# A change to a kernel

A Trainium2 kernel in Tile for eight cores. Each change is traced through the code before it is run; then its result is given, and at the end why.

## The inputs

From the reference program:

~~~python
kernel_name = 'mk_adj_seq_d2_adj_r2_edc3fb'
~~~

The reference program's inputs, by name, type and shape, before any split over the cores:

~~~text
x: bfloat16 [64, 128, 256]
adj: bfloat16 [64, 128, 128]
L0_gnn_Wq: bfloat16 [256, 256]
L0_gnn_bq: bfloat16 [256]
L0_gnn_Wk: bfloat16 [256, 256]
L0_gnn_bk: bfloat16 [256]
L0_gnn_Wv: bfloat16 [256, 256]
L0_gnn_bv: bfloat16 [256]
L0_gnn_Wo: bfloat16 [256, 256]
L0_gnn_bo: bfloat16 [256]
L0_gnn_g1: bfloat16 [256]
L0_gnn_b1: bfloat16 [256]
L0_gnn_g2: bfloat16 [256]
L0_gnn_b2: bfloat16 [256]
L0_gnn_Wf1: bfloat16 [256, 1024]
L0_gnn_bf1: bfloat16 [1024]
L0_gnn_Wf2: bfloat16 [1024, 256]
L0_gnn_bf2: bfloat16 [256]
L1_gnn_W1: bfloat16 [256, 256]
L1_gnn_a_src1: bfloat16 [8, 32]
L1_gnn_a_dst1: bfloat16 [8, 32]
L1_gnn_g1: bfloat16 [256]
L1_gnn_b1: bfloat16 [256]
L1_gnn_W2: bfloat16 [256, 256]
L1_gnn_a_src2: bfloat16 [1, 256]
L1_gnn_a_dst2: bfloat16 [1, 256]
L1_gnn_g2: bfloat16 [256]
L1_gnn_b2: bfloat16 [256]
~~~

## The kernel

This version passes the check below. Parts that the changes do not touch are left out, as marked.

~~~python
import math
import concourse.bass as bass
import concourse.tile as tile
from concourse import mybir
from concourse.libnrt import PhysicalAddress
from concourse.masks import make_identity
from concourse.replica_groups import get_dma_mask_from_physical, logical_to_physical_core_id
from concourse.kernels.custom_comms.operand import get_peer_info
BF = mybir.dt.bfloat16
F32 = mybir.dt.float32
AF = mybir.ActivationFunctionType
OP = mybir.AluOpType
AX = mybir.AxisListType
ET = mybir.EngineType
EIGHT = ("core_a", "core_b", "hbm")
G = 8
NP = 4
D = 256
H = 8
HD = 32
INV = 1.0 / math.sqrt(HD)
C0 = 0.0
C1 = 0.0
def input_shard_spec():
    return {"x": (EIGHT, None, None), "adj": (EIGHT, None, None)}
def kernel(tc, ins, outs):
# ... lines 27 to 29 left out
    with ExitStack() as ctx:
        ctx.enter_context(nc.allow_low_precision(reason="bf16 activations"))
        ctx.enter_context(nc.allow_non_contiguous_dma(reason="small"))
        cst = ctx.enter_context(tc.tile_pool(name="cst", bufs=1))
        wk = ctx.enter_context(tc.tile_pool(name="wk", bufs=2))
        w4 = ctx.enter_context(tc.tile_pool(name="w4", bufs=4))
        sm = ctx.enter_context(tc.tile_pool(name="sm", bufs=8))
        ps = ctx.enter_context(tc.tile_pool(name="ps", bufs=8, space=bass.MemoryType.PSUM))
        dr = ctx.enter_context(tc.tile_pool(name="dr", bufs=4, space=bass.MemoryType.DRAM))
        def mm():
            return ps.tile([128, 512], F32, name="mm")
        def mmb():
            return ps.tile([128, 1024], BF, name="mm")
        cur = {"load": None, "insts": []}
        NS = mybir.DependencyInfo(mybir.DependencyClass.NoSync, mybir.DependencyReason.DATA)
        def phase(table, after=()):
            ld = nc.scalar.preload_act_table_set(table)
            for i in cur["insts"] + list(after):
                tc.add_manual_dep(ld.ins, i.ins.name, NS, reason="table phase")
            cur["load"], cur["insts"] = ld, []
        def act(**kw):
            i = nc.scalar.activation(**kw)
            if kw["func"] in (AF.Exp, AF.Ln, AF.Gelu):
                tc.add_manual_dep(i.ins, cur["load"].ins.name, NS, reason="table phase")
                cur["insts"].append(i)
            return i
        EXPS, GELU = "natural_log_exp_and_others", "gelu_and_others"
        phase(EXPS)
        res = cst.tile([128, 2, NP * 512], BF, name="res")
        xs = cst.tile([128, G, D], BF, name="xs")
        adjs = cst.tile([128, G, 128], BF, name="adjs")
# ... lines 61 to 66 left out
        for i, ns in enumerate(vecs):
            t = cst.tile([32, 128], BF, name=f"prm{i}")
# ... lines 69 to 75 left out
        def vload(names):
            for n in names:
                i, r = divmod(row[n], 32)
                k = 8 if n == "L0_gnn_bf1" else 2
                nc.scalar.dma_start(out=prms[i][r:r + k, :], in_=ins[n].rearrange("(c p) -> c p", p=128))
        def wload(n, cols, kt=2):
            t = cst.tile([128, kt, cols], BF, name="w_" + n)
            nc.sync.dma_start(out=t[:], in_=ins[n].rearrange("(k p) n -> p k n", p=128))
            return t
# ... lines 85 to 92 left out
        rows = cst.tile([1, 6, 256], BF, name="rows")
# ... lines 94 to 98 left out
        w1x = cst.tile([128, 2, 264], BF, name="w1x")
        nc.sync.dma_start(out=w1x[:, :, 0:256], in_=ins["L1_gnn_W1"].rearrange("(k p) n -> p k n", p=128))
        w2x = cst.tile([128, 2, 257], BF, name="w2x")
        nc.sync.dma_start(out=w2x[:, :, 0:256], in_=ins["L1_gnn_W2"].rearrange("(k p) n -> p k n", p=128))
        nc.sync.dma_start(out=rows[:, 2, :], in_=ins["L1_gnn_a_src1"].rearrange("h k -> (h k)").unsqueeze(0))
        nc.sync.dma_start(out=rows[:, 3, :], in_=ins["L1_gnn_a_dst1"].rearrange("h k -> (h k)").unsqueeze(0))
        nc.sync.dma_start(out=rows[:, 4, :], in_=ins["L1_gnn_a_src2"][:])
        nc.sync.dma_start(out=rows[:, 5, :], in_=ins["L1_gnn_a_dst2"][:])
        ident = cst.tile([128, 128], BF, name="ident")
        make_identity(nc, ident[:])
        ones = cst.tile([128, 128], BF, name="ones")
        nc.gpsimd.memset(ones[:], 1.0)
        eps0 = cst.tile([128, 1], F32, name="eps0")
        nc.gpsimd.memset(eps0[:], 1e-5)
        eps1 = cst.tile([128, 1], F32, name="eps1")
        nc.gpsimd.memset(eps1[:], 1e-6)
        cm0 = cst.tile([128, 1], F32, name="cm0")
        nc.gpsimd.memset(cm0[:], C0 - 1.0)
        cm1 = cst.tile([128, 1], F32, name="cm1")
        nc.gpsimd.memset(cm1[:], C1)
        pc = cst.tile([128, 64], F32, name="pc")
        def col(n, c):
            return pc[:, row[n] + c:row[n] + c + 1]
        def ln_stats(src, n, eps, act=act):
            st = sm.tile([128, n, 6], F32, name="lnst")
            mv = sm.tile([128, n, 2], F32, name="lnmv")
            for i, a in enumerate(src):
                nc.vector.bn_stats(out=st[:, i, :], in_=a)
            for i in range(n):
                nc.vector.bn_aggr(out=mv[:, i, :], in_=st[:, i, :])
            rs = sm.tile([128, n], F32, name="lnrs")
            act(out=rs[:], in_=mv[:, :, 1], func=AF.Ln, bias=eps[:], scale=1.0)
            act(out=rs[:], in_=rs[:], func=AF.Exp, scale=-0.5)
            nm = sm.tile([128, n], F32, name="lnnm")
            nc.vector.scalar_tensor_tensor(out=nm[:], in0=mv[:, :, 0], scalar=-1.0, in1=rs[:], op0=OP.mult, op1=OP.mult)
            return rs, nm
        def ln_steps(src, n, eps):
            st = sm.tile([128, n, 6], F32, name="lnst")
            mv = sm.tile([128, n, 2], F32, name="lnmv")
            yield "V", 0.41 * n
            for i, a in enumerate(src):
                nc.vector.bn_stats(out=st[:, i, :], in_=a)
            for i in range(n):
                nc.vector.bn_aggr(out=mv[:, i, :], in_=st[:, i, :])
            yield "A", 0.45
            rs = sm.tile([128, n], F32, name="lnrs")
            act(out=rs[:], in_=mv[:, :, 1], func=AF.Ln, bias=eps[:], scale=1.0)
            act(out=rs[:], in_=rs[:], func=AF.Exp, scale=-0.5)
            yield "V", 0.08
            nm = sm.tile([128, n], F32, name="lnnm")
            nc.vector.scalar_tensor_tensor(out=nm[:], in0=mv[:, :, 0], scalar=-1.0, in1=rs[:], op0=OP.mult, op1=OP.mult)
            return rs, nm
        def ln_newton(src, n, eps):
            st = sm.tile([128, n, 6], F32, name="lnst")
            mv = sm.tile([128, n, 2], F32, name="lnmv")
            yield "V", 0.41 * n
            for i, a in enumerate(src):
                nc.vector.bn_stats(out=st[:, i, :], in_=a)
            for i in range(n):
                nc.vector.bn_aggr(out=mv[:, i, :], in_=st[:, i, :])
            h = sm.tile([128, n], F32, name="lnh")
            y = sm.tile([128, n], F32, name="lnrs")
            t = sm.tile([128, n], F32, name="lnt")
            nm = sm.tile([128, n], F32, name="lnnm")
            I32 = mybir.dt.int32
            yield "V", 0.07
            nc.vector.tensor_scalar(out=h[:], in0=mv[:, :, 1], scalar1=eps, scalar2=0.5, op0=OP.add, op1=OP.mult)
            yield "V", 0.07
            nc.vector.tensor_scalar(out=y[:].bitcast(I32), in0=h[:].bitcast(I32), scalar1=-0.5, scalar2=float(0x5F3759DF - (1 << 22)), op0=OP.mult, op1=OP.add)
            for _ in range(2):
                yield "V", 0.07
                nc.vector.tensor_tensor(out=t[:], in0=y[:], in1=y[:], op=OP.mult)
                yield "V", 0.07
                nc.vector.tensor_tensor(out=t[:], in0=t[:], in1=h[:], op=OP.mult)
                yield "V", 0.07
                nc.vector.scalar_tensor_tensor(out=y[:], in0=t[:], scalar=-1.5, in1=y[:], op0=OP.add, op1=OP.mult)
            yield "V", 0.08
            nc.vector.scalar_tensor_tensor(out=nm[:], in0=mv[:, :, 0], scalar=-1.0, in1=y[:], op0=OP.mult, op1=OP.mult)
            return y, nm
        def norm_steps(dst, src, rs, nm, n, e):
            for i in range(n):
                yield e, 0.26 if e == "V" else 0.53
                normalize(nc.vector if e == "V" else nc.gpsimd, dst[:, i, :], src(i), rs, nm, i)
        def tr_steps(dst, xn, n, gname, bname, engs):
            pt = []
            last = []
            for c in range(2):
                p_ = yield ("P", 0.11 * n) + (((last[0],),) if last else ())
                if not pt:
                    pt.append(mmb())
                v = pt[0][:].rearrange("p (c t) -> p c t", c=2)
                for i in range(n):
                    nc.tensor.transpose(v[:, c, i * 128:(i + 1) * 128], xn[:, i, c * 128:(c + 1) * 128], ident[:])
                last.append(p_)
            out = []
            for c in range(2):
                o_ = yield ("A" if engs[c] == "a" else "V", (0.32 if engs[c] == "v" else 0.45) if n == 2 else (0.45 if engs[c] == "v" else 0.6), (last[c],))
                affine(engs[c], dst[:, c, :], v[:, c, 0:n * 128], col(gname, c), col(bname, c))
                out.append(o_)
            return out
        def normalize(eng, dst, src, rs, nm, i):
            eng.tensor_scalar(out=dst, in0=src, scalar1=rs[:, i:i + 1], scalar2=nm[:, i:i + 1], op0=OP.mult, op1=OP.add)
        def transpose_affine(dst, xn, n, gname, bname, engs):
            pt = mmb()
            v = pt[:].rearrange("p (c t) -> p c t", c=2)
            for c in range(2):
                for i in range(n):
                    nc.tensor.transpose(v[:, c, i * 128:(i + 1) * 128], xn[:, i, c * 128:(c + 1) * 128], ident[:])
            for c in range(2):
                affine(engs[c], dst[:, c, :], v[:, c, 0:n * 128], col(gname, c), col(bname, c))
        def affine(e, dst, src, sc, bi):
            if e == "a":
                act(out=dst, in_=src, func=AF.Identity, bias=bi, scale=sc if sc is not None else 1.0)
            elif sc is None:
                nc.vector.tensor_scalar(out=dst, in0=src, scalar1=bi, scalar2=None, op0=OP.add)
            else:
                nc.vector.tensor_scalar(out=dst, in0=src, scalar1=sc, scalar2=bi, op0=OP.mult, op1=OP.add)
        def pcols(i):
            ptp = mmb()
            nc.tensor.transpose(ptp[:, 0:32], prms[i][:], ident[0:32, 0:32])
            nc.vector.tensor_copy(out=pc[:, 32 * i:32 * i + 32], in_=ptp[:, 0:32])
        pcols(0)
        qT = cst.tile([128, 2, 1024], BF, name="qT")
        kT = cst.tile([128, 2, 1024], BF, name="kT")
        V = cst.tile([128, G, H, 33], BF, name="V")
        nc.gpsimd.memset(V[:, :, :, 32:33], 1.0)
        m0 = cst.tile([128, G, 128], BF, name="m0")
        m1 = cst.tile([128, G, 128], BF, name="m1")
        bor = cst.tile([128, 256], BF, name="bor")
        bfr = cst.tile([128, 256], BF, name="bfr")
        def l0_proj(q):
            gs = range(4 * q, 4 * q + 4)
            rs, nm = yield from ln_steps([xs[:, g, :] for g in gs], 4, eps0)
            xn = wk.tile([128, 4, D], BF, name="xn")
            yield from norm_steps(xn, lambda i: xs[:, gs[i], :], rs, nm, 4, "V")
            nT = wk.tile([128, 2, 512], BF, name="nT")
# ... lines 235 to 253 left out
        def masks():
# ... lines 255 to 259 left out
            ew = w4.tile([128, 2, G, 128], BF, name="R")
# ... lines 261 to 269 left out
        def rowbias():
            bvB = cst.tile([128, 2, 128], BF, name="bvB")
# ... lines 272 to 284 left out
        def resid(p):
            yield "G", 1.1
            nc.gpsimd.tensor_tensor(out=xb[:, 2 * p:2 * p + 2], in0=xs[:, 2 * p:2 * p + 2], in1=bor[:].unsqueeze(1).to_broadcast([128, 2, D]), op=OP.add)
        rD = cst.tile([128, G, H], F32, name="rD")
        xb = xs
        hid = cst.tile([128, G, D], BF, name="hid")
        hb = hid
        attn = cst.tile([128, G, D], BF, name="attn")
        attT = cst.tile([128, 2, 1024], BF, name="attT")
        Es = {}
        def l0_sc(p):
            g0 = 2 * p
            E = w4.tile([128, 2, 2, 2, 2, 128], BF, name="R")
# ... lines 298 to 312 left out
        def l0_attn(p):
            g0 = 2 * p
            E = Es.pop(p)
# ... lines 316 to 335 left out
            for c in range(2):
                for j in range(2):
                    nc.tensor.transpose(v[:, c, j * 128:(j + 1) * 128], attn[:, g0 + j, c * 128:(c + 1) * 128], ident[:])
            yield ATTT, 0.33 if ATTT == "V" else 0.48
            if ATTT == "V":
                nc.vector.tensor_copy(out=attT[:, :, g0 * 128:(g0 + 2) * 128], in_=v[:, :, 0:256])
            else:
                act(out=attT[:, :, g0 * 128:(g0 + 2) * 128], in_=v[:, :, 0:256], func=AF.Copy)
            yield "P", 0.85
            o = mm()
# ... lines 346 to 348 left out
            yield "V", 0.6
            nc.vector.tensor_tensor(out=hid[:, g0:g0 + 2, :], in0=o[:].rearrange("p (g d) -> p g d", g=2), in1=xb[:, g0:g0 + 2, :], op=OP.add)
        h2T = cst.tile([128, 2, 1024], BF, name="h2T")
        def ffn_ln(p):
            g0 = 2 * p
            hs_ = [hid[:, g0 + j, :] for j in range(2)]
            rs, nm = yield from (ln_newton(hs_, 2, 1e-5) if p in NEWT2 else ln_steps(hs_, 2, eps0))
            xn = w4.tile([128, 2, D], BF, name="xn2")
            yield from norm_steps(xn, lambda j: hid[:, g0 + j, :], rs, nm, 2, NORM2[p])
            yield from tr_steps(h2T[:, :, g0 * 128:(g0 + 2) * 128], xn, 2, "L0_gnn_g2", "L0_gnn_b2", "va")
        def ffn_bias(p):
            g0 = 2 * p
            yield "G", 1.1
            nc.gpsimd.tensor_tensor(out=hb[:, g0:g0 + 2, :], in0=hid[:, g0:g0 + 2, :], in1=bfr[:].unsqueeze(1).to_broadcast([128, 2, D]), op=OP.add)
        gT = cst.tile([128, 8, 1024], BF, name="gT")
        def ffn_up(q):
            sl = slice(512 * q, 512 * q + 512)
            for c in range(8):
                p_ = yield "P", 0.75, ()
                u = mm()
                for k in range(2):
                    nc.tensor.matmul(u[:], lhsT=wf1[:, k, c * 128:(c + 1) * 128], rhs=h2T[:, k, sl], start=k == 0, stop=k == 1)
                yield "A", 0.58, (p_,)
                act(out=gT[:, c, sl], in_=u[:], func=AF.Gelu, bias=pc[:, row["bf1"] + c:row["bf1"] + c + 1])
        x3 = hid
        def ffn_down(p):
            g0 = 2 * p
            for j in range(2):
                for cc_ in range(0, 8, 4):
                    p_ = yield "P", 0.65, ()
                    if j == 0 and cc_ == 0:
                        o = mm()
                    for c in range(cc_, cc_ + 4):
                        nc.tensor.matmul(o[:, j * 256:(j + 1) * 256], lhsT=gT[:, c, (g0 + j) * 128:(g0 + j + 1) * 128], rhs=wf2[:, c, :], start=c == 0, stop=c == 7)
            yield "V", 0.6, (p_,)
            nc.vector.tensor_tensor(out=x3[:, g0:g0 + 2, :], in0=o[:].rearrange("p (g d) -> p g d", g=2), in1=hb[:, g0:g0 + 2, :], op=OP.add)
        ws2 = cst.tile([128, 2, 128], BF, name="ws2")
        wst = cst.tile([128, 2, 48], BF, name="wst")
        nc.gpsimd.memset(wst[:], 0.0)
        blk = cst.tile([48, 8, 128], BF, name="blk")
        sel = cst.tile([48, 8, 128], BF, name="sel")
# ... lines 390 to 392 left out
        abs_ = cst.tile([128, 4, 256], BF, name="abs")
        def l1_weights():
# ... lines 395 to 400 left out
            tmp = w4.tile([128, 4, 2, 256], BF, name="R")
            red = cst.tile([128, 2, 2, 8], F32, name="wred")
            red2 = cst.tile([128, 2, 2], F32, name="wred2")
# ... lines 404 to 413 left out
            yield "G", 0.5
            nc.gpsimd.tensor_copy(out=w1x[:, :, 256:264], in_=red[:, 1])
            for o in (0, 32):
                nc.gpsimd.tensor_copy(out=wst[:, :, o:o + 8], in_=red[:, 1])
                nc.gpsimd.tensor_copy(out=wst[:, :, o + 8:o + 16], in_=red[:, 0])
            yield "G", 0.5
            nc.gpsimd.tensor_copy(out=w2x[:, :, 256:257], in_=red2[:, 1].unsqueeze(2))
            for k in range(2):
                nc.gpsimd.tensor_copy(out=ws2[:, k, :], in_=red2[:, 0, k:k + 1].to_broadcast([128, 128]))
        H1 = cst.tile([128, G, H, 33], BF, name="H1")
        H2 = cst.tile([128, G, 257], BF, name="H2")
        x4 = attn
        snd = [cst.tile([128, 512], BF, name=f"snd{p}") for p in range(NP)]
        rts = {}
        nT3 = {}
        def l1_a0(p):
            g0 = 2 * p
            xs_ = [x3[:, g0 + j, :] for j in range(2)]
            rs, nm = yield from (ln_newton(xs_, 2, 1e-6) if p in NEWT3 else ln_steps(xs_, 2, eps1))
            xn = w4.tile([128, 2, D], BF, name="xn3")
            yield from norm_steps(xn, lambda j: x3[:, g0 + j, :], rs, nm, 2, NORM3[p])
            nT = w4.tile([128, 2, 256], BF, name="nT3")
            yield from tr_steps(nT, xn, 2, "L1_gnn_g1", "L1_gnn_b1", TR3)
            nT3[p] = nT
        def l1_a1(p):
            g0 = 2 * p
            nT = nT3[p]
            n_ = ()
            p_ = yield "P", 0.43, n_
            sr = mm()
            for k in range(2):
                nc.tensor.matmul(sr[0:48, 0:256], lhsT=wst[:, k, :], rhs=nT[:, k, :], start=k == 0, stop=k == 1)
            yield "A", 0.27, (p_,)
            rt = w4.tile([48, 256], BF, name="rt")
            act(out=rt[:], in_=sr[0:48, 0:256], func=AF.Copy)
            rts[p] = rt
            for j in range(2):
# ... lines 451 to 459 left out
        def l1_a2(p):
            g0 = 2 * p
            rt = rts[p]
            R = w4.tile([128, 2, 8, 128], BF, name="R")
# ... lines 464 to 483 left out
            for j in range(2):
# ... lines 485 to 491 left out
                rd = sm.tile([128, H], F32, name="rd1")
                nc.vector.reciprocal(out=rd[:], in_=ov[:, :, 32])
                yield "V", 0.34
                t = w4.tile([128, H, HD], BF, name="att1")
                nc.vector.tensor_tensor(out=t[:], in0=ov[:, :, 0:32], in1=rd[:].unsqueeze(2).to_broadcast([128, H, HD]), op=OP.mult)
                yield X4E, 0.63 if X4E == "G" else 0.2
                (nc.gpsimd if X4E == "G" else nc.vector).tensor_tensor(out=x4[:, g, :], in0=t[:].rearrange("p h d -> p (h d)"), in1=x3[:, g, :], op=OP.add)
        def l1_b(p):
            g0 = 2 * p
            rs, nm = yield from ln_steps([x4[:, g0 + j, :] for j in range(2)], 2, eps1)
            xn = w4.tile([128, 2, D], BF, name="xn4")
            yield from norm_steps(xn, lambda j: x4[:, g0 + j, :], rs, nm, 2, NORM4[p])
            nT = w4.tile([128, 2, 256], BF, name="nT4")
# ... lines 505 to 510 left out
            V2 = w4.tile([128, 2, 128], BF, name="V2")
            act(out=V2[:].rearrange("p g n -> p (g n)"), in_=vp[:, 0:256], func=AF.Exp, scale=-0.8)
            A2 = sm.tile([128, 2], F32, name="A2")
            C2 = sm.tile([128, 2], F32, name="C2")
            R = w4.tile([128, 2, 128], BF, name="R2")
# ... lines 516 to 532 left out
            for j in range(2):
# ... lines 534 to 538 left out
                rd = sm.tile([128, 1], F32, name="rd2")
# ... lines 540 to 544 left out
        viol = cst.tile([128, 4], BF, name="viol")
        cnt = cst.tile([128, 4], F32, name="cnt")
        nc.vector.memset(cnt[:], 0.0)
        def guard_weights():
            yield "G", 4.0
            av = adjs[:].rearrange("p g m -> p (g m)")
            far = w4.tile([128, G * 128], BF, name="R")
# ... lines 552 to 554 left out
            mx = cst.tile([128, 1], F32, name="gmx")
# ... lines 556 to 559 left out
            wc = cst.tile([128, 2, 18], BF, name="gwc")
# ... lines 561 to 563 left out
            sq = cst.tile([128, 2, 2, 18], BF, name="gsq")
# ... lines 565 to 573 left out
            bd = cst.tile([1, 3, 18], F32, name="gbd")
# ... lines 575 to 583 left out
        def guard():
            yield "V", 0.6
            dv = rD[:].rearrange("p g h -> p (g h)")
            t0 = cst.tile([128, 64], F32, name="gt0")
# ... lines 588 to 597 left out
            tot = cst.tile([1, 1], F32, name="gtot")
            nc.vector.tensor_reduce(out=tot[:], in_=p2[0:1, 0:4], axis=AX.X, op=OP.add)
            flg = cst.tile([1, 1], mybir.dt.int32, name="flg")
            nc.vector.tensor_scalar(out=flg[:], in0=tot[:], scalar1=0.5, scalar2=None, op0=OP.is_gt)
            gv.append(nc.values_load(flg[0:1, 0:1], min_val=0, max_val=1))
        def guarded():
            with tc.tile_pool(name="sl", bufs=1) as sl:
                with tc.If(gv[0] > 0, preferred_fallthrough_block=False):
                    with tc.For_i(0, G, 1) as g:
                        slow(sl, g)
        joined = cst.tile([128, 1], BF, name="joined")
        nc.gpsimd.memset(res[:, 1, 0:1], 0.0)
        def slow(sl, g):
            A = nc.scalar.activation
            t = bass.ds(g * 128, 128)
            def norm(src, eps, gn, bn):
                rs, nm = ln_stats([src], 1, eps, A)
                xn = sl.tile([128, 1, D], BF, name="s_xn")
                normalize(nc.vector, xn[:, 0, :], src, rs, nm, 0)
                nT = sl.tile([128, 2, 128], BF, name="s_nT")
                transpose_affine(nT, xn, 1, gn, bn, "vv")
                return nT
            def soft(l, a, wgt, out, rhs):
                mx = sm.tile([128, 1], F32, name="s_mx")
                nc.vector.tensor_reduce(out=mx[:], in_=l[:], axis=AX.X, op=OP.max)
                nc.vector.tensor_scalar(out=mx[:], in0=mx[:], scalar1=-1.0, scalar2=None, op0=OP.mult)
                e = sl.tile([128, 128], F32, name="s_e")
                A(out=e[:], in_=l[:], func=AF.Exp, bias=mx[:], scale=1.0)
                z = sm.tile([128, 2], F32, name="s_z")
                nc.vector.tensor_reduce(out=z[:, 0:1], in_=e[:], axis=AX.X, op=OP.add)
                if wgt is not None:
                    nc.vector.tensor_tensor(out=e[:], in0=e[:], in1=wgt, op=OP.mult)
                    nc.vector.tensor_reduce(out=z[:, 1:2], in_=e[:], axis=AX.X, op=OP.add)
                    nc.vector.tensor_scalar(out=z[:, 0:1], in0=z[:, 0:1], scalar1=1e-6, scalar2=None, op0=OP.mult)
                    nc.vector.tensor_tensor(out=z[:, 0:1], in0=z[:, 0:1], in1=z[:, 1:2], op=OP.max)
                nc.vector.reciprocal(out=z[:, 0:1], in_=z[:, 0:1])
                w = sl.tile([128, 128], BF, name="s_w")
                nc.vector.tensor_scalar(out=w[:], in0=e[:], scalar1=z[:, 0:1], scalar2=None, op0=OP.mult)
                pt = mmb()
                nc.tensor.transpose(pt[:, 0:128], w[:], ident[:])
                wT = sl.tile([128, 128], BF, name="s_wT")
                nc.vector.tensor_copy(out=wT[:], in_=pt[:, 0:128])
                n = rhs.shape[-1]
                o = mm()
                nc.tensor.matmul(o[:, 0:n], lhsT=wT[:], rhs=rhs, start=True, stop=True)
                nc.vector.tensor_copy(out=out, in_=o[:, 0:n])
            l = sl.tile([128, 128], F32, name="s_l")
            a2 = sl.tile([128, 128], F32, name="s_a2")
            aw = sl.tile([128, 128], F32, name="s_aw")
            ag_ = sl.tile([128, 128], BF, name="s_ag")
            nc.vector.tensor_copy(out=ag_[:].unsqueeze(1), in_=adjs[:, bass.ds(g, 1), :])
            ag = ag_[:]
            Vg = sl.tile([128, H, 33], BF, name="s_V")
            nc.vector.tensor_copy(out=Vg[:].unsqueeze(1), in_=V[:, bass.ds(g, 1), :, :])
            xg = sl.tile([128, D], BF, name="s_xg")
            nc.vector.tensor_copy(out=xg[:].unsqueeze(1), in_=xb[:, bass.ds(g, 1), :])
            qg = sl.tile([128, 2, 2, 128], BF, name="s_q")
            nc.vector.tensor_copy(out=qg[:, 0], in_=qT[:, :, t])
            nc.vector.tensor_copy(out=qg[:, 1], in_=kT[:, :, t])
            nc.vector.tensor_scalar(out=a2[:], in0=ag, scalar1=2.0, scalar2=-1.0, op0=OP.mult, op1=OP.add)
            nc.vector.tensor_scalar(out=aw[:], in0=ag, scalar1=0.75, scalar2=0.25, op0=OP.mult, op1=OP.add)
            at = sl.tile([128, D], BF, name="s_at")
            for h in range(H):
                rp, c = slice(32 * (h % 4), 32 * (h % 4) + 32), h // 4
                o = mm()
                nc.tensor.matmul(o[:, 0:128], lhsT=qg[rp, 0, c, :], rhs=qg[rp, 1, c, :], start=True, stop=True)
                nc.vector.scalar_tensor_tensor(out=l[:], in0=o[:, 0:128], scalar=INV, in1=a2[:], op0=OP.mult, op1=OP.add)
                soft(l, None, aw[:], at[:, h * 32:(h + 1) * 32], Vg[:, h, 0:32])
            pt = mmb()
            for c in range(2):
                nc.tensor.transpose(pt[:, c * 128:(c + 1) * 128], at[:, c * 128:(c + 1) * 128], ident[:])
            aT = sl.tile([128, 2, 128], BF, name="s_aT")
            nc.vector.tensor_copy(out=aT[:].rearrange("p c n -> p (c n)"), in_=pt[:, 0:256])
            o = mm()
            for k in range(2):
                nc.tensor.matmul(o[:, 0:256], lhsT=aT[:, k, :], rhs=wo[:, k, :], start=k == 0, stop=k == 1)
            hs = sl.tile([128, D], BF, name="s_h")
            nc.vector.tensor_tensor(out=hs[:], in0=o[:, 0:256], in1=xg[:], op=OP.add)
            nT = norm(hs[:], eps0, "L0_gnn_g2", "L0_gnn_b2")
            nc.vector.tensor_tensor(out=hs[:], in0=hs[:], in1=bfr[:], op=OP.add)
            gs = sl.tile([128, 8, 128], BF, name="s_g")
            for c in range(8):
                u = mm()
                for k in range(2):
                    nc.tensor.matmul(u[:, 0:128], lhsT=wf1[:, k, c * 128:(c + 1) * 128], rhs=nT[:, k, :], start=k == 0, stop=k == 1)
                A(out=gs[:, c, :], in_=u[:, 0:128], func=AF.Gelu, bias=pc[:, row["bf1"] + c:row["bf1"] + c + 1])
            o = mm()
            for c in range(8):
                nc.tensor.matmul(o[:, 0:256], lhsT=gs[:, c, :], rhs=wf2[:, c, :], start=c == 0, stop=c == 7)
            nc.vector.tensor_tensor(out=hs[:], in0=o[:, 0:256], in1=hs[:], op=OP.add)
            idf = sl.tile([128, 128], F32, name="s_id")
            nc.vector.tensor_copy(out=idf[:], in_=ident[:])
            def gat(w, src, gn, bn, nh, asrc, adst, dst):
                nT = norm(src, eps1, gn, bn)
                o = mm()
                for k in range(2):
                    nc.tensor.matmul(o[:, 0:256], lhsT=nT[:, k, :], rhs=w[:, k, 0:256], start=k == 0, stop=k == 1)
                hh = sl.tile([128, D], BF, name="s_hh")
                nc.vector.tensor_copy(out=hh[:], in_=o[:, 0:256])
                st = sl.tile([128, 2, nh], F32, name=f"s_st{nh}")
                tb = sl.tile([128, D], F32, name="s_tb")
                for i, av in enumerate((asrc, adst)):
                    nc.vector.tensor_tensor(out=tb[:], in0=o[:, 0:256], in1=av, op=OP.mult)
                    nc.vector.tensor_reduce(out=st[:, i, :], in_=tb[:].rearrange("p (h d) -> p h d", h=nh), axis=AX.X, op=OP.add)
                dd = D // nh
                for h in range(nh):
                    nc.vector.tensor_copy(out=l[:], in_=st[:, 1, h:h + 1].to_broadcast([128, 128]))
                    p = mm()
                    nc.tensor.matmul(p[:, 0:128], lhsT=l[:], rhs=idf[:], start=True, stop=True)
                    u = sl.tile([128, 128], F32, name="s_u")
                    nc.vector.tensor_scalar(out=u[:], in0=p[:, 0:128], scalar1=st[:, 0, h:h + 1], scalar2=None, op0=OP.add)
                    nc.vector.scalar_tensor_tensor(out=u[:], in0=u[:], scalar=0.2, in1=u[:], op0=OP.mult, op1=OP.max)
                    nc.vector.tensor_tensor(out=u[:], in0=u[:], in1=ag, op=OP.add)
                    soft(u, None, None, at[:, h * dd:(h + 1) * dd], hh[:, h * dd:(h + 1) * dd])
                nc.vector.tensor_tensor(out=dst, in0=at[:], in1=src, op=OP.add)
            x4s = sl.tile([128, D], BF, name="s_x4")
            gat(w1x, hs[:], "L1_gnn_g1", "L1_gnn_b1", H, abs_[:, 0, :], abs_[:, 1, :], x4s[:])
            gat(w2x, x4s[:], "L1_gnn_g2", "L1_gnn_b2", 1, abs_[:, 2, :], abs_[:, 3, :], res[:, 1, bass.ds(g * 256, 256)])
        def select(p):
            return nc.vector.tensor_copy(out=snd[p][:].unsqueeze(1), in_=res[:, bass.ds(gv[0], 1), p * 512:(p + 1) * 512])
        ATTT, X4E = "V", "G"
        NORM2, NORM3, NORM4 = "GGVV", "GGGG", "GGGG"
        TR3 = TR4 = "aa"
        NEWT2, NEWT3 = (2, 3), (0, 1)
        START = {"proj0": 2.9, "proj1": 5.0, "masks": 6.5, "rowbias": 7.0, "pcols1": 9.0, "w1": 13.5}
        def one(f, *a, eng="V", cost=0.0):
            def g():
                yield eng, cost
                f(*a)
            return g
        def merge(streams):
            free = {"P": 0.0, "A": 0.0, "V": 0.0, "G": 0.0}
            done, active, waiting = {}, [], list(streams)
            def advance(st):
                try:
                    d = st["g"].send(st["id"])
                except StopIteration:
                    return False
                st["next"] = d
                deps = [st["id"]] if len(d) == 2 else list(d[2])
                st["ready"] = max([st["t0"]] + [st["ops"][x] + (0.06 if st["eng"][x] == d[0] else 0.22) for x in deps if x is not None])
                return True
            def release():
                again = True
                while again:
                    again = False
                    for st in list(waiting):
                        if all(x in done for x in st[4]):
                            waiting.remove(st)
                            o = {"name": st[0], "prio": st[1], "g": st[2](*st[3]), "id": None, "ops": {}, "eng": {}, "n": 0,
                                 "t0": max([START.get(st[0], 0.0)] + [done[x] + 0.2 for x in st[4]])}
                            if advance(o):
                                active.append(o)
                            else:
                                done[o["name"]] = o["t0"]
                                again = True
            release()
            while active:
                def key(o):
                    e = o["next"][0]
                    st = max(o["ready"], free[e]) if e != "*" else max([o["ready"]] + list(free.values()))
                    return (round(st / TICK), o["prio"], st)
                o = min(active, key=key)
                e, c = o["next"][0], o["next"][1]
                if e == "*":
                    st = max([o["ready"]] + list(free.values()))
                    for x in free:
                        free[x] = st + c
                else:
                    st = max(o["ready"], free[e])
                    free[e] = st + c
                i = o["n"]
                o["n"] += 1
                o["ops"][i] = st + c
                o["eng"][i] = e
                o["id"] = i
                if not advance(o):
                    active.remove(o)
                    done[o["name"]] = max(o["ops"].values())
                    release()
            assert not waiting, [x[0] for x in waiting]
            return done
        TICK = 0.12
        def branch(table):
            guarded()
            phase(table, after=[nc.vector.tensor_copy(out=joined[:], in_=res[:, 1, 0:1])])
        S = []
        def add(name, prio, f, args=(), after=()):
            S.append((name, prio, f, args, list(after)))
        add("proj0", 0, l0_proj, (0,))
        add("proj1", 4, l0_proj, (1,))
        add("masks", 3, masks)
        add("rowbias", 5, rowbias)
        add("pcols1", 6, one(pcols, 1, eng="P", cost=0.1), (), ["proj1"])
        add("w1", 20, l1_weights, (), ["proj1"])
        add("gw", 21, guard_weights, (), ["w1", "pcols1"])
        for p in range(NP):
            q = p // 2
            add(f"res{p}", 8, resid, (p,), [f"proj{q}", "rowbias"])
            add(f"sc{p}", 5 + p, l0_sc, (p,), [f"proj{q}"] + ([f"attn{p - 3}"] if p == 3 else []))
            add(f"attn{p}", 5 + p, l0_attn, (p,), [f"sc{p}", "masks", f"res{p}"])
            add(f"ln{p}", 5 + p, ffn_ln, (p,), [f"attn{p}", "pcols1"])
            add(f"hb{p}", 15, ffn_bias, (p,), [f"ln{p}"])
            add(f"down{p}", 10 + p, ffn_down, (p,), [f"up{q}", f"hb{p}"] + ([f"down{p - 1}"] if p % 2 else []))
            add(f"a0{p}", 10 + p, l1_a0, (p,), [f"down{p}"] + ([] if p in NEWT3 else ["expsB"]))
            add(f"a1{p}", 10 + p, l1_a1, (p,), [f"a0{p}", "w1", "expsB"])
            add(f"a2{p}", 10 + p, l1_a2, (p,), [f"a1{p}", "expsB"])
            add(f"b{p}", 10 + p, l1_b, (p,), [f"a2{p}", "expsB"])
        add("geluA", 0, one(phase, GELU, eng="A", cost=1.3), (), ["sc0", "sc1", "sc2", "sc3", "ln0", "ln1"])
        add("up0", 1, ffn_up, (0,), ["geluA"])
        add("guard", 9, guard, (), ["attn0", "attn1", "attn2", "attn3", "gw"])
        add("up1", 2, ffn_up, (1,), ["geluA", "ln2", "ln3", "up0"])
        add("expsB", 0, one(branch, EXPS, eng="*", cost=1.5), (), ["up1", "guard", "down0", "down1"])
        with tc.manual_schedule(engines={ET.PE, ET.Activation, ET.DVE, ET.Pool}):
            merge(S)
        recv = cst.tile([128, NP, 8, 512], BF, name="recv")
        outv = out.rearrange("(r c g) p d -> c p r g d", r=8, c=NP)
        with tc.collective(replica_groups=[list(range(8))], shared_outs=[recv[:]], sems=NP) as cc:
            for k in range(NP):
                for arm in tc.SwitchCoreId([ET.Pool, ET.SP], n=128):
                    r = arm.logical % 8
                    dst = logical_to_physical_core_id(arm.logical - r)
                    if r == 0:
                        if k == 0:
                            cc.wait_entry_barrier(synchronizes=[recv[:]])
                        cnt = sum(bin(get_dma_mask_from_physical(logical_to_physical_core_id(arm.logical + q), dst)).count("1") for q in range(1, 8))
                        nc.sync.dma_start(out=outv[k, :, 0], in_=snd[k][:].rearrange("p (g d) -> p g d", g=2))
                        cc.wait_inc(cc.sems[k], cnt, acquire=[recv[:, k]])
                        for q in range(1, 8):
                            nc.sync.dma_start(out=outv[k, :, q], in_=recv[:, k, q, :].rearrange("p (g d) -> p g d", g=2))
                    else:
                        info = get_peer_info(arm.pa, PhysicalAddress.from_phys(dst, node_id=arm.pa.node_id))
                        cc.remote_dma(recv[:, k, r, :], snd[k][:], remote_sem=cc.sems[k], pid=info.peer_pid, routing_id=info.peer_routing_id, dma_engine_mask=info.peer_dma_mask)
~~~

## The check

Each version is built for the chip and then run in the instruction-level simulator with its race detector on. The run must end, and the outputs must be finite and agree with the reference within bounds. A version can fail by a data race, a semaphore race, a deadlock, NaN or inf, wrong values, a read of memory that it has not written, or a refusal by the build. The simulator fills memory that was never written with NaN and refuses most reads of bytes that still belong to an earlier tile. Tile gives a tile its slot at its first write; tiles of one tag take their slots in the order in which the code first writes them, while other ready work may be reordered; a deadlock over slots is found when the kernel is built. The race detector takes semaphore waits and drains, with what follows from them, as order. Queue order serves between TensorE's matmuls and transposes, except in the row-tile case below; on another engine it does not order a compute instruction's write after an earlier compute instruction's read, whatever the distance. It also counts as data races, when nothing orders them, two engines on one PSUM bank and 32-partition quadrant, reads included; two matmuls from different row tiles of one tiling mode into one bank and quadrant; and two Pool instructions in which different Q7 cores both read or both write the same 16 partitions, the cores being counted from each operand's start partition. A wait on an engine's compute instruction covers its earlier compute instructions. Most reads of SBUF or PSUM bytes last written under another tensor's name are refused, padding included.

## Change 1, to the kernel above

~~~diff
--- before.py
+++ after.py
@@ -609,53 +609,56 @@
         nc.gpsimd.memset(res[:, 1, 0:1], 0.0)
         def slow(sl, g):
             A = nc.scalar.activation
+            P = nc.gpsimd
+            def acopy(out, in_):
+                A(out=out, in_=in_, func=AF.Copy)
             t = bass.ds(g * 128, 128)
             def norm(src, eps, gn, bn):
                 rs, nm = ln_stats([src], 1, eps, A)
                 xn = sl.tile([128, 1, D], BF, name="s_xn")
-                normalize(nc.vector, xn[:, 0, :], src, rs, nm, 0)
+                normalize(P, xn[:, 0, :], src, rs, nm, 0)
                 nT = sl.tile([128, 2, 128], BF, name="s_nT")
-                transpose_affine(nT, xn, 1, gn, bn, "vv")
+                transpose_affine(nT, xn, 1, gn, bn, "aa")
                 return nT
             def soft(l, a, wgt, out, rhs):
                 mx = sm.tile([128, 1], F32, name="s_mx")
                 nc.vector.tensor_reduce(out=mx[:], in_=l[:], axis=AX.X, op=OP.max)
-                nc.vector.tensor_scalar(out=mx[:], in0=mx[:], scalar1=-1.0, scalar2=None, op0=OP.mult)
+                P.tensor_scalar(out=mx[:], in0=mx[:], scalar1=-1.0, scalar2=None, op0=OP.mult)
                 e = sl.tile([128, 128], F32, name="s_e")
                 A(out=e[:], in_=l[:], func=AF.Exp, bias=mx[:], scale=1.0)
                 z = sm.tile([128, 2], F32, name="s_z")
                 nc.vector.tensor_reduce(out=z[:, 0:1], in_=e[:], axis=AX.X, op=OP.add)
                 if wgt is not None:
-                    nc.vector.tensor_tensor(out=e[:], in0=e[:], in1=wgt, op=OP.mult)
+                    P.tensor_tensor(out=e[:], in0=e[:], in1=wgt, op=OP.mult)
                     nc.vector.tensor_reduce(out=z[:, 1:2], in_=e[:], axis=AX.X, op=OP.add)
-                    nc.vector.tensor_scalar(out=z[:, 0:1], in0=z[:, 0:1], scalar1=1e-6, scalar2=None, op0=OP.mult)
-                    nc.vector.tensor_tensor(out=z[:, 0:1], in0=z[:, 0:1], in1=z[:, 1:2], op=OP.max)
+                    P.tensor_scalar(out=z[:, 0:1], in0=z[:, 0:1], scalar1=1e-6, scalar2=None, op0=OP.mult)
+                    P.tensor_tensor(out=z[:, 0:1], in0=z[:, 0:1], in1=z[:, 1:2], op=OP.max)
                 nc.vector.reciprocal(out=z[:, 0:1], in_=z[:, 0:1])
                 w = sl.tile([128, 128], BF, name="s_w")
-                nc.vector.tensor_scalar(out=w[:], in0=e[:], scalar1=z[:, 0:1], scalar2=None, op0=OP.mult)
+                P.tensor_scalar(out=w[:], in0=e[:], scalar1=z[:, 0:1], scalar2=None, op0=OP.mult)
                 pt = mmb()
                 nc.tensor.transpose(pt[:, 0:128], w[:], ident[:])
                 wT = sl.tile([128, 128], BF, name="s_wT")
-                nc.vector.tensor_copy(out=wT[:], in_=pt[:, 0:128])
+                acopy(wT[:], pt[:, 0:128])
                 n = rhs.shape[-1]
                 o = mm()
                 nc.tensor.matmul(o[:, 0:n], lhsT=wT[:], rhs=rhs, start=True, stop=True)
-                nc.vector.tensor_copy(out=out, in_=o[:, 0:n])
+                acopy(out, o[:, 0:n])
             l = sl.tile([128, 128], F32, name="s_l")
             a2 = sl.tile([128, 128], F32, name="s_a2")
             aw = sl.tile([128, 128], F32, name="s_aw")
             ag_ = sl.tile([128, 128], BF, name="s_ag")
-            nc.vector.tensor_copy(out=ag_[:].unsqueeze(1), in_=adjs[:, bass.ds(g, 1), :])
+            P.tensor_copy(out=ag_[:].unsqueeze(1), in_=adjs[:, bass.ds(g, 1), :])
             ag = ag_[:]
             Vg = sl.tile([128, H, 33], BF, name="s_V")
-            nc.vector.tensor_copy(out=Vg[:].unsqueeze(1), in_=V[:, bass.ds(g, 1), :, :])
+            P.tensor_copy(out=Vg[:].unsqueeze(1), in_=V[:, bass.ds(g, 1), :, :])
             xg = sl.tile([128, D], BF, name="s_xg")
-            nc.vector.tensor_copy(out=xg[:].unsqueeze(1), in_=xb[:, bass.ds(g, 1), :])
+            P.tensor_copy(out=xg[:].unsqueeze(1), in_=xb[:, bass.ds(g, 1), :])
             qg = sl.tile([128, 2, 2, 128], BF, name="s_q")
-            nc.vector.tensor_copy(out=qg[:, 0], in_=qT[:, :, t])
-            nc.vector.tensor_copy(out=qg[:, 1], in_=kT[:, :, t])
-            nc.vector.tensor_scalar(out=a2[:], in0=ag, scalar1=2.0, scalar2=-1.0, op0=OP.mult, op1=OP.add)
-            nc.vector.tensor_scalar(out=aw[:], in0=ag, scalar1=0.75, scalar2=0.25, op0=OP.mult, op1=OP.add)
+            P.tensor_copy(out=qg[:, 0], in_=qT[:, :, t])
+            P.tensor_copy(out=qg[:, 1], in_=kT[:, :, t])
+            P.tensor_scalar(out=a2[:], in0=ag, scalar1=2.0, scalar2=-1.0, op0=OP.mult, op1=OP.add)
+            P.tensor_scalar(out=aw[:], in0=ag, scalar1=0.75, scalar2=0.25, op0=OP.mult, op1=OP.add)
             at = sl.tile([128, D], BF, name="s_at")
             for h in range(H):
                 rp, c = slice(32 * (h % 4), 32 * (h % 4) + 32), h // 4
@@ -667,14 +670,14 @@
             for c in range(2):
                 nc.tensor.transpose(pt[:, c * 128:(c + 1) * 128], at[:, c * 128:(c + 1) * 128], ident[:])
             aT = sl.tile([128, 2, 128], BF, name="s_aT")
-            nc.vector.tensor_copy(out=aT[:].rearrange("p c n -> p (c n)"), in_=pt[:, 0:256])
+            acopy(aT[:].rearrange("p c n -> p (c n)"), pt[:, 0:256])
             o = mm()
             for k in range(2):
                 nc.tensor.matmul(o[:, 0:256], lhsT=aT[:, k, :], rhs=wo[:, k, :], start=k == 0, stop=k == 1)
             hs = sl.tile([128, D], BF, name="s_h")
             nc.vector.tensor_tensor(out=hs[:], in0=o[:, 0:256], in1=xg[:], op=OP.add)
             nT = norm(hs[:], eps0, "L0_gnn_g2", "L0_gnn_b2")
-            nc.vector.tensor_tensor(out=hs[:], in0=hs[:], in1=bfr[:], op=OP.add)
+            P.tensor_tensor(out=hs[:], in0=hs[:], in1=bfr[:], op=OP.add)
             gs = sl.tile([128, 8, 128], BF, name="s_g")
             for c in range(8):
                 u = mm()
@@ -686,14 +689,14 @@
                 nc.tensor.matmul(o[:, 0:256], lhsT=gs[:, c, :], rhs=wf2[:, c, :], start=c == 0, stop=c == 7)
             nc.vector.tensor_tensor(out=hs[:], in0=o[:, 0:256], in1=hs[:], op=OP.add)
             idf = sl.tile([128, 128], F32, name="s_id")
-            nc.vector.tensor_copy(out=idf[:], in_=ident[:])
+            P.tensor_copy(out=idf[:], in_=ident[:])
             def gat(w, src, gn, bn, nh, asrc, adst, dst):
                 nT = norm(src, eps1, gn, bn)
                 o = mm()
                 for k in range(2):
                     nc.tensor.matmul(o[:, 0:256], lhsT=nT[:, k, :], rhs=w[:, k, 0:256], start=k == 0, stop=k == 1)
                 hh = sl.tile([128, D], BF, name="s_hh")
-                nc.vector.tensor_copy(out=hh[:], in_=o[:, 0:256])
+                acopy(hh[:], o[:, 0:256])
                 st = sl.tile([128, 2, nh], F32, name=f"s_st{nh}")
                 tb = sl.tile([128, D], F32, name="s_tb")
                 for i, av in enumerate((asrc, adst)):
@@ -701,15 +704,16 @@
                     nc.vector.tensor_reduce(out=st[:, i, :], in_=tb[:].rearrange("p (h d) -> p h d", h=nh), axis=AX.X, op=OP.add)
                 dd = D // nh
                 for h in range(nh):
-                    nc.vector.tensor_copy(out=l[:], in_=st[:, 1, h:h + 1].to_broadcast([128, 128]))
+                    P.tensor_copy(out=l[:], in_=st[:, 1, h:h + 1].to_broadcast([128, 128]))
                     p = mm()
                     nc.tensor.matmul(p[:, 0:128], lhsT=l[:], rhs=idf[:], start=True, stop=True)
                     u = sl.tile([128, 128], F32, name="s_u")
-                    nc.vector.tensor_scalar(out=u[:], in0=p[:, 0:128], scalar1=st[:, 0, h:h + 1], scalar2=None, op0=OP.add)
-                    nc.vector.scalar_tensor_tensor(out=u[:], in0=u[:], scalar=0.2, in1=u[:], op0=OP.mult, op1=OP.max)
-                    nc.vector.tensor_tensor(out=u[:], in0=u[:], in1=ag, op=OP.add)
+                    A(out=u[:], in_=p[:, 0:128], func=AF.Identity, bias=st[:, 0, h:h + 1], scale=1.0)
+                    P.tensor_scalar(out=l[:], in0=u[:], scalar1=0.2, scalar2=None, op0=OP.mult)
+                    P.tensor_tensor(out=u[:], in0=u[:], in1=l[:], op=OP.max)
+                    P.tensor_tensor(out=u[:], in0=u[:], in1=ag, op=OP.add)
                     soft(u, None, None, at[:, h * dd:(h + 1) * dd], hh[:, h * dd:(h + 1) * dd])
-                nc.vector.tensor_tensor(out=dst, in0=at[:], in1=src, op=OP.add)
+                P.tensor_tensor(out=dst, in0=at[:], in1=src, op=OP.add)
             x4s = sl.tile([128, D], BF, name="s_x4")
             gat(w1x, hs[:], "L1_gnn_g1", "L1_gnn_b1", H, abs_[:, 0, :], abs_[:, 1, :], x4s[:])
             gat(w2x, x4s[:], "L1_gnn_g2", "L1_gnn_b2", 1, abs_[:, 2, :], abs_[:, 3, :], res[:, 1, bass.ds(g * 256, 256)])
~~~

### Trace

1. The hunks, in order.
 - Top of `slow`: new names `P = nc.gpsimd` and `acopy` (ScalarE Copy). No buffer.
 - `norm`: `normalize` moves to Pool, writing `s_xn` and reading `src`, `lnrs`, `lnnm`. `transpose_affine` takes "aa", so ScalarE reads the PSUM tile and writes `s_nT`.
 - `soft`: negation of `mx`, product `e*wgt`, two ops on `z`, and `w` move to Pool; `wT` and `out` move to ScalarE.
 - Set-up copies (`s_ag`, `s_V`, `s_xg`, `s_q`) and `a2`, `aw` move to Pool, with `bass.ds(g, 1)` and `t`.
 - `aT` and `hh` move to ScalarE; the `bfr` add, `idf`, the `l` broadcast and the final `dst` add move to Pool.
 - The `u` chain: ScalarE Identity with bias from `st`, then Pool writes `l` as scratch, takes the max, adds `ag`.
 No pool, tag or tile shape changes.

2. `A` and `act` in `affine`. `transpose_affine(..., "aa")` calls `affine("a", ...)`, whose line is `act(out=dst, in_=src, func=AF.Identity, bias=bi, scale=...)`. That `act` is the outer wrapper, not `A`. Does the wrapper add a manual dependency from inside the loop to an instruction outside it? Its test is `if kw["func"] in (AF.Exp, AF.Ln, AF.Gelu)`. Identity is not in the tuple, so nothing is appended to `cur["insts"]` and no edge is made. `col(gname, c)` is a [128,1] fp32 SBUF slice of `pc`, as scale and as bias; both are pointer operands the engine takes. The wrapper acts here as a plain `activation`.

3. PSUM and Pool. Most of the new Pool operands are taken in turn. `normalize`: `src` is `hs[:]` or `x4s[:]`, both SBUF; `rs`, `nm` are in `sm`. `soft`: `mx`, `e`, `z`, `wgt=aw`, `w` are SBUF. Set-up: `adjs`, `V`, `xb`, `qT`, `kT` are `cst` tiles. `idf` reads `ident`. `l` reads `st`, SBUF. `tensor_scalar` on `l` reads `u`, SBUF. The final add reads `at` and `src`, writes `x4s` or `res`. The ops that read `o` or `p` are on VectorE (`hs` adds, `scalar_tensor_tensor` on `l`, `tb`) or ScalarE (`u`, `hh`, `out`); `aT` and `wT`, also on ScalarE, read `pt`. No Pool instruction names a PSUM tile.

4. Op legality on Pool. `tensor_scalar` with two [P,1] pointer scalars already runs there: `norm_steps` with "G" calls `normalize(nc.gpsimd, ...)`. `tensor_tensor` with add is in `resid`. Are `OP.max` and `OP.mult` in `tensor_tensor` allowed? The skill lists elementwise add/mul/max as possible on GPSIMD but slower; the fp32 path is ordinary. Notably `scalar_tensor_tensor` was not moved: it was split into `tensor_scalar` plus `tensor_tensor`. `tensor_copy` from a broadcast [128,128] source is already done on Pool for `ws2`. Mixed dtypes (`u` fp32 + `ag` bf16; `e` fp32 to `w` bf16) are converted as usual.

5. Dynamic slices on Pool. `adjs[:, bass.ds(g, 1), :]` with `g` a loop variable was read by VectorE and now by Pool. Does Pool have `g`? `tc.For_i` has no engine restriction in its call, `For_i(0, G, 1)`, and the loop back edge spans all engines. The destination `res[:, 1, bass.ds(g * 256, 256)]` is now written by Pool; trips g=0, 3, 7 cover columns 0–255, 768–1023, 1792–2047 of 2048, in bounds. `qT[:, :, t]` with t = g*128 reaches 896–1023 of 1024. `gv` came from `nc.values_load(flg...)` with no engine list, and the `tc.If` is for all engines as before.

6. Scratch reuse of `l`. Trip h of `gat`: Pool writes `l` (broadcast of st[:,1,h]); the PE matmul reads `l` as lhsT; ScalarE writes `u` from `p`; then `P.tensor_scalar(out=l[:], in0=u[:], ...)` overwrites `l`. Can it overwrite before PE has read it? `u` depends on `p`, which is the matmul's completed output, and Tile tracks the WAR on `l` itself. Next trip writes `l` on Pool after `tensor_tensor(in1=l)` on Pool read it: a write after an earlier read on one engine, needing a wait; Tile's history holds both accesses. Between them stand `soft`'s VectorE `tensor_reduce` and ScalarE Exp on `u`, but nothing forces the next broadcast behind them except Tile's tracking and the single-buffer `u`. The broadcast's input `st` is unchanged, so early issue is value-safe. Inside `soft(u, ...)` the parameter `l` shadows the outer one, so the reduction reads `u`.

7. The value of the leaky step. Before: max(0.2u, u). After: l = 0.2u, u = max(u, l). Same. At u=-1 both give -0.2. The Identity with bias `st[:, 0, h:h+1]`, scale 1.0 gives p + st, as before. `mx` becomes -max, used as bias in Exp: same.

8. Pool core hazard. Two Pool instructions where different Q7 cores touch the same 16 partitions, counted from the operand start. All moved operands begin at partition 0 with 128 partitions, so core k always has 16k..16k+15. In attention the slice `qg[rp, ...]` starting at 32, 64, 96 is read by PE only. The `l` matmul across row tiles (K=32) is unchanged and is evacuated by VectorE as before.

9. PSUM banks. In `soft`, ScalarE reads `pt` and `o` where VectorE did. `o` in `gat` is read by ScalarE (`hh`) and by VectorE (`tb` products): same bank, 128 partitions. Is that an unordered read-read collision? Both reads are of one tile, and Tile's bank tracking serializes two engines on one bank within a tensor, reads included. `acopy(hh[:], o[:, 0:256])` comes first, then the two `tb` multiplies wait for it. `at` slices are written by ScalarE and read by PE or Pool afterwards, tracked.

10. Activation tables. The Copy and Identity functions are fillers in every set, so they cause no wrong table. Exp, Ln, Gelu in `slow` go through `nc.scalar.activation` as before; `phase(table, after=...)` reloads after the branch via the `joined` copy, which reads `res[:, 1, 0:1]`. That read follows Pool's write in the branch instead of VectorE's; it is a tracked dependency across the block, and the `memset` on `res` is Pool too.

11. Space and manual schedule. `branch` runs in `merge` inside `tc.manual_schedule(engines={PE, Activation, DVE, Pool})`; all engines newly used are in that set and code order is their order. Does code order make a slot cycle? In `soft`, `mx` and `z` have 8 buffers under their own tags; `s_e`, `s_w`, `s_wT`, `s_u` are single. Trip h+1 first writes `s_e` after trip h's Pool read for `w`, earlier in code. `mm` tiles rotate over 8 slots; each is evacuated before the next eight. Every wait points backward in the written order, so no cycle forms. Tile sizes are unchanged.

12. In-place Pool ops: `e = e*wgt`, `z = max(z, z1)`, `hs = hs + bfr` each read and write identical addresses. `hs` before the add is read by VectorE `bn_stats` and Pool `normalize` in `norm`; both reads are tracked before the write. `ident` and `bfr` are written long before, under their own names.

13. Weighing. No certain fault appears. The riskiest new access is `l` as scratch on Pool over the matmul's operand, closed by `u` coming from that matmul's `p`. Next are the register-held slices on Pool, closed by a loop over all engines; the builder's view of them is not printed. `values_load` and the left-out part of `guard` do not change. The forecast is a pass.

Verdict before the run: it passes the check (chance of passing: 84 in 100).

### Result

The version was refused by the build.

~~~text
AssertionError: tensor_tensor on nc.gpsimd: max with in0 dt.float32, in1 dt.float32 and out dt.float32 has no Pool-engine datapath: with a floating-point out the Pool engine runs only pow, or add, subtract and mult on floating-point inputs (neuron-cc: NCC_IBIR766 "the Pool engine only supports pow/add/subtract/mult for float TensorTensor", or NCC_IXCG966 / NCC_IXCG083 when in0 is a 32- or 64-bit integer); use nc.vector.tensor_tensor
~~~

## Trying a fix

The build refuses a `max` given to `nc.gpsimd.tensor_tensor` with in0, in1 and out all float32: with a floating-point output, Pool runs only pow, or add, subtract and mult on floating-point inputs. The change put two such calls on Pool. In `soft`, `z` is a float32 tile, and `P.tensor_tensor(out=z[:, 0:1], ..., op=OP.max)` is traced first, in the attention loop, where `wgt` is `aw[:]`. In `gat`, the split leaky step takes the max of float32 `u` and `l` the same way; mending only `z` would leave that refusal. The message's dtypes fit both calls. One repair is to supply an engine that has this op. VectorE had both maxima before and is the one that the message names; the surrounding Pool multiplies and adds are allowed and stay.

~~~diff
--- before.py
+++ after.py
@@ -633,5 +633,5 @@
                     nc.vector.tensor_reduce(out=z[:, 1:2], in_=e[:], axis=AX.X, op=OP.add)
                     P.tensor_scalar(out=z[:, 0:1], in0=z[:, 0:1], scalar1=1e-6, scalar2=None, op0=OP.mult)
-                    P.tensor_tensor(out=z[:, 0:1], in0=z[:, 0:1], in1=z[:, 1:2], op=OP.max)
+                    nc.vector.tensor_tensor(out=z[:, 0:1], in0=z[:, 0:1], in1=z[:, 1:2], op=OP.max)
                 nc.vector.reciprocal(out=z[:, 0:1], in_=z[:, 0:1])
                 w = sl.tile([128, 128], BF, name="s_w")
@@ -711,5 +711,5 @@
                     A(out=u[:], in_=p[:, 0:128], func=AF.Identity, bias=st[:, 0, h:h + 1], scale=1.0)
                     P.tensor_scalar(out=l[:], in0=u[:], scalar1=0.2, scalar2=None, op0=OP.mult)
-                    P.tensor_tensor(out=u[:], in0=u[:], in1=l[:], op=OP.max)
+                    nc.vector.tensor_tensor(out=u[:], in0=u[:], in1=l[:], op=OP.max)
                     P.tensor_tensor(out=u[:], in0=u[:], in1=ag, op=OP.add)
                     soft(u, None, None, at[:, h * dd:(h + 1) * dd], hh[:, h * dd:(h + 1) * dd])
~~~

No `max` remains in a Pool `tensor_tensor`; the others there are `mult` or `add` on floating-point inputs. The new crossings between Pool and VectorE on `z`, `u` and `l` are tile accesses that Tile orders, including the next broadcast into `l` after the VectorE read. No tile or PSUM access is added. The remaining risk is a fault the refusal hid, such as a register-held slice or a Pool `tensor_scalar` form. A pass is likely. Chance of passing: 86 in 100.

The patched version passed the check.

The run confirms that with both maxima on VectorE the version builds and passes; nothing was run on a chip. It does not show which call was refused, nor that both had to move, as the hunks were not tried apart. The patch cures the fault for the check, giving up only those two operations on Pool; the leaky step's product into `l` stays there. The printed lines show no third such call.

## Why change 1 failed

The build's message supplies the rule: an operation's presence on Pool does not make its form with two float tensors legal there. The Trainium skill (GPSIMD Engine Reference) advises VectorE for elementwise max and gives speed as the reason, which settles no question of legality. Before the change these maxima stood on `nc.vector`, which the rule does not cover.

On a chip. The build refuses this version, so no program exists and nothing reaches a chip.

The trace in hindsight. Step 4 reached the right question, "Are `OP.max` and `OP.mult` in `tensor_tensor` allowed?", and closed it with "the fp32 path is ordinary". The support was a skill line on speed, read as a statement of legality; the `add` in `resid` and the `tensor_scalar` of `normalize` do not cover a max of two tensors.

The printed kernel gave reason to doubt: none of its printed Pool `tensor_tensor` calls uses `OP.max`; they are all adds. Step 12 listed `z = max(z, z1)` among Pool operations and checked only addresses.

Step 6 is also wrong in a side claim: it credits "the single-buffer `u`" with holding the next broadcast back. That broadcast writes `l`. Pool is in the manual schedule, so by step 11's own account code order holds, and the broadcast follows `soft`'s Pool write of `w`.

Step 13 ranked `l` as scratch as the riskiest access and the register-held slices next. The patched version keeps both and passed; the fault was an operation, which step 13 does not list.

To carry over. When elementwise work is moved from VectorE to Pool, check the operation of each `tensor_tensor` with a floating-point output against the message's list, which is pow, or add, subtract and mult on floating-point inputs; a note that Pool is slower at an operation does not show that the build accepts it.
